# PSUM bank layout of the attention loop, and the mix stage rebuilt around the reference's head-major reshape, with folded loads of x and folded stores of the output

A Trainium2 kernel in raw Bass, reviewed for correctness before it was run.

## The reference

~~~python
import numpy as np
import jax
import jax.numpy as jnp
def _softmax(x, axis=-1):
    return jax.nn.softmax(x, axis=axis)
def _gelu(x):
    return jax.nn.gelu(x, approximate=True)
def _silu(x):
    return jax.nn.silu(x)
def _sigmoid(x):
    return jax.nn.sigmoid(x)
def _layernorm(x, axis=-1, eps=1e-05):
    m = jnp.mean(x, axis=axis, keepdims=True)
    v = jnp.var(x, axis=axis, keepdims=True)
    return (x - m) / jnp.sqrt(v + eps)
def _scatter_add(tgt, idx, src, axis=0):
    return tgt.at[idx].add(src)
def _segment_sum(src, seg, n):
    return jax.ops.segment_sum(src, seg, n)
kernel_name = 'mk_flamingo_gated_d1_seqx_r8_395466'
def setup_inputs(seed: int=0):
    np.random.seed(seed)
    _w = jnp.asarray
    def _rec_inputs():
        import jax
        import jax.numpy as jnp
        _rk = jax.random.key(seed)
        x = 7.22e-05 + 1 * jax.random.normal(jax.random.fold_in(_rk, 1), (8, 256, 128), jnp.float32)
        _lenS = 256 - jax.random.randint(jax.random.fold_in(_rk, 7), (8,), 0, max(1, 256 // 4) + 1, jnp.int32)
        _lenS2 = 1601 - jax.random.randint(jax.random.fold_in(_rk, 8), (8,), 0, max(1, 1601 // 4) + 1, jnp.int32)
        _ctx_1024P = jax.random.normal(jax.random.fold_in(_rk, 11), (8, 16, 128), jnp.float32)
        _ctx_1024c = jax.random.dirichlet(jax.random.fold_in(_rk, 511), 0.3 * jnp.ones((16,), jnp.float32), (8, 1601))
        _ctx_1024t = jnp.einsum('bsk,bkd->bsd', _ctx_1024c, _ctx_1024P)
        _ctx_1024t = _ctx_1024t * jax.lax.rsqrt(jnp.mean(jnp.square(_ctx_1024t)) + 1e-12) * 0.953939
        ctx_1024 = 4.13588e-05 + 0.999923 * (_ctx_1024t + 0.3 * jax.random.normal(jax.random.fold_in(_rk, 611), (8, 1601, 128), jnp.float32))
        _g = jax.random.normal(jax.random.fold_in(_rk, 9001), (2, 1), jnp.float32)
        _g = jnp.sign(_g) * jnp.maximum(jnp.abs(_g), 1.0) + (_g == 0) * 1.0
        g_xattn = _g[0]
        g_ffn = _g[1]
        return (x, ctx_1024, g_xattn, g_ffn)
    x, ctx_1024, g_xattn, g_ffn = _rec_inputs()
    def _L0_xattn_setup():
        import jax, jax.numpy as jnp
        import numpy as np
        B, L, S, D, H = (4, 256, 256, 128, 16)
        E = D // H
        key = jax.random.key(seed)
        ks = jax.random.split(key, 7)
        sc = 1.0 / np.sqrt(D)
        return {'q': jax.random.normal(ks[0], (B, L, D), dtype=jnp.float32), 'k': jax.random.normal(ks[1], (B, S, D), dtype=jnp.float32), 'v': jax.random.normal(ks[2], (B, S, D), dtype=jnp.float32), 'Wq': jax.random.normal(ks[3], (D, D), dtype=jnp.float32) * sc, 'bq': jnp.zeros((D,), dtype=jnp.float32), 'Wo': jax.random.normal(ks[4], (D, D), dtype=jnp.float32) * sc, 'bo': jnp.zeros((D,), dtype=jnp.float32)}
    _L0_xattn_all = _L0_xattn_setup()
    _L0_xattn_in = {k: v for k, v in _L0_xattn_all.items() if k in ('Wq', 'bq', 'Wo', 'bo')}
    del _L0_xattn_all
    def _L0_ffn_setup():
        import jax, jax.numpy as jnp
        import numpy as np
        H = 128
        I = 64
        E = 64
        G = 8
        TOPK_GROUP = 4
        K = 8
        I_SH = 128
        SCALE = 2.5
        def _route(x, router_w, e_bias):
            T = x.shape[0]
            scores = jax.nn.sigmoid(x.astype(jnp.float32) @ router_w.T.astype(jnp.float32))
            sfc = jax.lax.stop_gradient(scores) + e_bias[None, :]
            group_scores = jax.lax.top_k(sfc.reshape(T, G, E // G), 2)[0].sum(-1)
            _, gidx = jax.lax.top_k(group_scores, TOPK_GROUP)
            gmask = jax.nn.one_hot(gidx, G, dtype=sfc.dtype).sum(1)
            smask = jnp.repeat(gmask, E // G, axis=1)
            masked = jnp.where(smask > 0, sfc, 0.0)
            _, topk_idx = jax.lax.top_k(masked, K)
            w = jnp.take_along_axis(scores, topk_idx, axis=1)
            w = w / (w.sum(-1, keepdims=True) + 1e-20)
            return (topk_idx, w * SCALE)
        key = jax.random.key(seed)
        ks = jax.random.split(key, 9)
        s = 0.02
        return {'hidden_states': jax.random.normal(ks[0], (2, 128, H), jnp.float32), 'router_w': jax.random.normal(ks[1], (E, H), jnp.float32) * s, 'e_bias': jnp.zeros((E,), jnp.float32), 'Wg': jax.random.normal(ks[2], (E, H, I), jnp.float32) * s, 'Wu': jax.random.normal(ks[3], (E, H, I), jnp.float32) * s, 'Wd': jax.random.normal(ks[4], (E, I, H), jnp.float32) * s, 'SWg': jax.random.normal(ks[5], (H, I_SH), jnp.float32) * s, 'SWu': jax.random.normal(ks[6], (H, I_SH), jnp.float32) * s, 'SWd': jax.random.normal(ks[7], (I_SH, H), jnp.float32) * s}
    _L0_ffn_all = _L0_ffn_setup()
    _L0_ffn_in = {k: v for k, v in _L0_ffn_all.items() if k in ('router_w', 'e_bias', 'Wg', 'Wu', 'Wd', 'SWg', 'SWu', 'SWd')}
    del _L0_ffn_all
    return {'x': x, 'ctx_1024': ctx_1024, 'g_xattn': g_xattn, 'g_ffn': g_ffn, 'L0_xattn_Wq': _L0_xattn_in['Wq'], 'L0_xattn_bq': _L0_xattn_in['bq'], 'L0_xattn_Wo': _L0_xattn_in['Wo'], 'L0_xattn_bo': _L0_xattn_in['bo'], 'L0_ffn_router_w': _L0_ffn_in['router_w'], 'L0_ffn_e_bias': _L0_ffn_in['e_bias'], 'L0_ffn_Wg': _L0_ffn_in['Wg'], 'L0_ffn_Wu': _L0_ffn_in['Wu'], 'L0_ffn_Wd': _L0_ffn_in['Wd'], 'L0_ffn_SWg': _L0_ffn_in['SWg'], 'L0_ffn_SWu': _L0_ffn_in['SWu'], 'L0_ffn_SWd': _L0_ffn_in['SWd']}
def reference(x, ctx_1024, g_xattn, g_ffn, L0_xattn_Wq, L0_xattn_bq, L0_xattn_Wo, L0_xattn_bo, L0_ffn_router_w, L0_ffn_e_bias, L0_ffn_Wg, L0_ffn_Wu, L0_ffn_Wd, L0_ffn_SWg, L0_ffn_SWu, L0_ffn_SWd):
    import jax
    import jax.numpy as jnp
    def _L0_xattn_ref(q, k, v, Wq, bq, Wo, bo):
        import jax, jax.numpy as jnp
        import numpy as np
        B, L, S, D, H = (4, 256, 256, 128, 16)
        E = D // H
        b, l, _ = q.shape
        s = k.shape[1]
        qp = (q @ Wq.T + bq).reshape(b, l, H, E)
        kp = (k @ Wq.T + bq).reshape(b, s, H, E)
        vp = (v @ Wq.T + bq).reshape(b, s, H, E)
        scale = 1.0 / np.sqrt(E)
        scores = jnp.einsum('blhe,bshe->bhls', qp, kp)
        attn = jax.nn.softmax(scale * scores, axis=-1)
        out = jnp.einsum('bhls,bshd->blhd', attn, vp)
        out = jnp.transpose(out, (0, 2, 1, 3)).reshape(b, l, H * E)
        return out @ Wo.T + bo
    def _L0_ffn_ref(hidden_states, router_w, e_bias, Wg, Wu, Wd, SWg, SWu, SWd):
        import jax, jax.numpy as jnp
        import numpy as np
        H = 128
        I = 64
        E = 64
        G = 8
        TOPK_GROUP = 4
        K = 8
        I_SH = 128
        SCALE = 2.5
        def _route(x, router_w, e_bias):
            T = x.shape[0]
            scores = jax.nn.sigmoid(x.astype(jnp.float32) @ router_w.T.astype(jnp.float32))
            sfc = jax.lax.stop_gradient(scores) + e_bias[None, :]
            group_scores = jax.lax.top_k(sfc.reshape(T, G, E // G), 2)[0].sum(-1)
            _, gidx = jax.lax.top_k(group_scores, TOPK_GROUP)
            gmask = jax.nn.one_hot(gidx, G, dtype=sfc.dtype).sum(1)
            smask = jnp.repeat(gmask, E // G, axis=1)
            masked = jnp.where(smask > 0, sfc, 0.0)
            _, topk_idx = jax.lax.top_k(masked, K)
            w = jnp.take_along_axis(scores, topk_idx, axis=1)
            w = w / (w.sum(-1, keepdims=True) + 1e-20)
            return (topk_idx, w * SCALE)
        orig_shape = hidden_states.shape
        x = hidden_states.reshape(-1, orig_shape[-1])
        T = x.shape[0]
        topk_idx, topk_w = _route(x, router_w, e_bias)
        coef = jnp.zeros((T, E), topk_w.dtype).at[jnp.arange(T)[:, None], topk_idx].add(topk_w)
        g = jnp.einsum('th,ehi->tei', x, Wg)
        u = jnp.einsum('th,ehi->tei', x, Wu)
        h = jax.nn.silu(g) * u * coef[:, :, None]
        moe_out = jnp.einsum('tei,eih->th', h, Wd)
        shared = jax.nn.silu(x @ SWg) * (x @ SWu) @ SWd
        return (moe_out + shared).reshape(orig_shape)
    x = x + jnp.tanh(g_xattn[0]) * _L0_xattn_ref(_layernorm(x, axis=-1), ctx_1024, ctx_1024, L0_xattn_Wq, L0_xattn_bq, L0_xattn_Wo, L0_xattn_bo)
    x = x + jnp.tanh(g_ffn[0]) * _L0_ffn_ref(_layernorm(x, axis=-1), L0_ffn_router_w, L0_ffn_e_bias, L0_ffn_Wg, L0_ffn_Wu, L0_ffn_Wd, L0_ffn_SWg, L0_ffn_SWu, L0_ffn_SWd)
    return x
_drawn_inputs = setup_inputs
def setup_inputs(seed=0):
    import zlib
    import numpy as np
    out = dict(_drawn_inputs(seed))
    spreads = {'L0_xattn_bq': (0.0, 0.1), 'L0_xattn_bo': (0.0, 0.1), 'L0_ffn_e_bias': (0.0, 0.8)}
    factors = {'L0_ffn_router_w': 8.0,
     'L0_ffn_Wg': 8.0,
     'L0_ffn_Wu': 8.0,
     'L0_ffn_Wd': 8.0,
     'L0_ffn_SWg': 8.0,
     'L0_ffn_SWu': 8.0,
     'L0_ffn_SWd': 8.0}
    for name, (base, spread) in spreads.items():
        noise = np.random.default_rng([zlib.crc32(name.encode()), seed]).standard_normal(out[name].shape)
        drawn = base * np.exp(spread * noise) if base else spread * noise
        out[name] = jnp.asarray(drawn.astype(out[name].dtype))
    for name, factor in factors.items():
        out[name] = (out[name] * factor).astype(out[name].dtype)
    return out
~~~

## The kernel before

This version failed with a data race:

~~~text
PsumBankConflict: PSUM bank conflict (core 0): PE WRITE(ps) and the earlier DVE READ(ps) both use PSUM bank 6, partitions 0-31, and nothing orders them: the earlier instruction is DVE instruction #206 and engine PE is only synchronized with DVE instructions through #205. Two engines may not access one 2048-byte PSUM bank within the same 32-partition quadrant at the same time, reads included and whether or not their bytes overlap (here partitions 0-127 on DVE and 0-8 on PE): the bank is one single-ported RAM per partition and the hardware does not arbitrate. On trn2 the NEFF runs to completion and NRT reports TRAINIUM_NC_ERROR_TYPE_PSUM_COLLISION (NRT_EXEC_COMPLETED_WITH_ERR, code 1004), a colliding read can return corrupted data and a colliding Activation or DVE write is mostly dropped; measured for every pairing of a PE write, an Activation read or write and a DVE read or write in one block, clean across quadrants and across banks. Order the two with a semaphore wait, or put them on different banks. (neuron-cc's scheduler fences such pairs, in a pass concourse does not run; Tile serializes the accesses to each PSUM bank.)
Prior Instruction I-4250 : DVE TensorCopy out=[dt.float32@o_sb_set:R[DVE_tmp_4255][[8448, 128], [1, 256]]] in=[dt.float32@ps_set+3328:[[4096, 128], [1, 256]]]  update:S[out_free]++1
[cut]
~~~

Parts that the change does not touch are left out, as marked.

~~~python
from contextlib import ExitStack
import concourse.bass as bass
from concourse import mybir
F32 = mybir.dt.float32
F32R = mybir.dt.float32r
BF16 = mybir.dt.bfloat16
ALU = mybir.AluOpType
ACT = mybir.ActivationFunctionType
AX = mybir.AxisListType
P = 128
HEADS, E = 16, 8
QUAD = 4
EPS = 1e-5
ROUTE_SCALE = 2.5
TOPK_GROUP, TOPK, GROUPS = 4, 8, 8
PICKED = -3.0e38
FILLER = -1.0e38
SLOTS = [(0, 0, 0), (8, 0, 1), (16, 0, 2), (24, 1, 0), (40, 1, 1), (48, 2, 0)]
SHIFT_ROW, SHIFT_ROWS = 32, 2
SLOTS4 = 4
PROBS = 4
def build(nc, x, ctx, g_x, g_f, Wq, bq, Wo, bo, router_w, e_bias, Wg, Wu, Wd, SWg, SWu, SWd, out):
    B, L, D = x.shape
    S = ctx.shape[1]
    NE, _, I = Wg.shape
    T = B * L // P
    ST = -(-S // P)
    LAST = S - (ST - 1) * P
    CH = 4 * P
    SC = -(-S // CH)
    SPAD = ST * P
    NQ = B * HEADS // QUAD
    QPB = HEADS // QUAD
    SCALE = float(E) ** -0.5
    assert D == P and HEADS * E == P and L == 2 * P and QPB == SLOTS4 and ST % 2 == 1
    k_parts = nc.dram_tensor("k_parts", [3, B, P, SPAD], BF16).ap()
    q_parts = nc.dram_tensor("q_parts", [3, P, B * L], BF16).ap()
    with ExitStack() as top:
        def sb(name, shape, dt=F32, where=top):
            return where.enter_context(nc.sbuf_tensor(name, shape, dt))
        def sem(name):
            return top.enter_context(nc.semaphore(name))
        ps = top.enter_context(nc.psum_tensor("ps", [P, 8, CH], F32))
# ... lines 44 to 62 left out
def project(nc, v):
# ... lines 64 to 66 left out
    B, L, D, S, T, ST, LAST, CH, SC = (v[n] for n in ("B", "L", "D", "S", "T", "ST", "LAST", "CH", "SC"))
    k_parts, q_parts, NE = v["k_parts"], v["q_parts"], v["NE"]
    v_sb = v["v_sb"]
    with ExitStack() as local:
        def sb(name, shape, dt=F32):
            return local.enter_context(nc.sbuf_tensor(name, shape, dt))
# ... lines 73 to 108 left out
        with nc.Block() as block:
            @block.sync
            def _(sp):
                for i, w in enumerate((v["Wq"], v["Wo"])):
                    sp.dma_start(w_raw[:, i, :], w).then_inc(loaded_small, 16)
                sp.dma_start(w_raw[0:NE, 2, :], v["router_w"]).then_inc(loaded_small, 16)
                sp.dma_start(bq_col[:, :], v["bq"].rearrange("(p a) -> p a", a=1)).then_inc(loaded_small, 16)
                row = lambda a: a.rearrange("(a n) -> a n", a=1)
                sp.dma_start(bq_b[:, :], row(v["bq"]).to_broadcast((P, P))).then_inc(loaded_small, 16)
                sp.dma_start(v["bo_b"][:, :], row(v["bo"]).to_broadcast((P, P))).then_inc(loaded_small, 16)
                sp.dma_start(v["eb_b"][:, :], row(v["e_bias"]).to_broadcast((P, NE))).then_inc(loaded_small, 16)
                sp.dma_start(v["gates"][:, 0:1], row(v["g_x"]).to_broadcast((P, 1))).then_inc(loaded_small, 16)
                sp.dma_start(v["gates"][:, 1:2], row(v["g_f"]).to_broadcast((P, 1))).then_inc(loaded_small, 16)
                for n, (kind, b, c) in enumerate(chunks):
                    if kind == "q":
# ... lines 124 to 127 left out
                    if n >= 4:
                        sp.wait_ge(chunk_turned, n - 3)
                    whole = sum(1 for _, r in tiles(kind, c) if r == P)
                    first = c * CH
# ... lines 132 to 138 left out
            @block.gpsimd
            def _(pool):
                nc.gpsimd.memset(ident[:, :], 0.0).then_inc(ident_made, 1)
                pool.wait_ge(ident_made, 1)
                nc.gpsimd.affine_select(out=ident[:, :], in_=ident[:, :], compare_op=ALU.not_equal, fill=1.0,
                                        base=0, pattern=[[-1, P]], channel_multiplier=1).then_inc(ident_ready, 1)
                for n, (kind, b, c) in enumerate(chunks):
                    w, s = width(kind, c), n % 2
                    pool.wait_ge(part1, n + 1)
                    nc.gpsimd.tensor_tensor(rest[:, s, 0:w], full[:, s, 0:w], parts[:, s, 0, 0:w], ALU.subtract)\
                      .then_inc(rest1, 1)
                    pool.wait_ge(part2, n + 1)
                    nc.gpsimd.tensor_tensor(parts[:, s, 2, 0:w], rest[:, s, 0:w], parts[:, s, 1, 0:w], ALU.subtract)\
                      .then_inc(part3, 1)
                    pool.wait_ge(part3, n + 1)
                    if kind == "k":
                        to = k_parts[:, b, :, c * CH:c * CH + w]
                    else:
                        to = q_parts[:, :, c * CH:c * CH + w]
                    pool.dma_start(to.rearrange("t p s -> p t s"), parts[:, s, :, 0:w]).then_inc(parts_out[s], 16)
                for s in range(2):
                    pool.wait_ge(parts_out[s], 16 * len(range(s, len(chunks), 2)))
            @block.tensor
            def _(pe):
# ... lines 163 to 229 left out
            def _(dve):
                dve.wait_ge(loaded_small, 9 * 16)
                values = 0
                for n, (kind, b, c) in enumerate(chunks):
                    w, s = width(kind, c), n % 2
                    if n == 4:
                        dve.wait_ge(loaded_x, 16)
                        for t in range(T):
                            nc.vector.bn_stats(stats[:, t, :], x_sb[:, t, :]).then_inc(stat_done, 1)
                        for t in range(T):
                            dve.wait_ge(stat_done, t + 1)
# ... lines 241 to 243 left out
                    if n == 12:
# ... lines 245 to 247 left out
                        for t in range(T):
                            nc.vector.tensor_scalar(xn[:, t, :], x_sb[:, t, :], moments[:, t, 0:1], rstd[:, t:t + 1],
                                                    ALU.subtract, ALU.mult).then_inc(xn_ready, 1)
                    dve.wait_ge(k_done, n + 1)
                    if n >= 2:
# ... lines 253 to 255 left out
                    if kind == "k":
# ... lines 257 to 264 left out
                        if whole < len(tiles(kind, c)):
                            last = nc.vector.tensor_tensor(v_sb[0:LAST, b, ST - 1, :],
                                                           ps[0:LAST, 4 + s, whole * P:(whole + 1) * P],
                                                           bq_b[0:LAST, :], ALU.add)
                        last.then_inc(v_saved, 1)
def attend(nc, v):
    sem, ps, ident, o_sb, v_sb = v["sem"], v["ps"], v["ident"], v["o_sb"], v["v_sb"]
    B, L, S, ST, LAST, CH, SC, NQ, SCALE = (v[n] for n in ("B", "L", "S", "ST", "LAST", "CH", "SC", "NQ", "SCALE"))
    k_parts, q_parts, SPAD = v["k_parts"], v["q_parts"], v["SPAD"]
    LT = L // P
    MAXES = QUAD * LT * SC
    BM, BO, BT = 4, 6, 7
    TURN_AT, TURN_CHUNKS = 3, 10
    LOADS = 2 * 2 * len(SLOTS) * 16
    with ExitStack() as local:
        def sb(name, shape, dt=F32):
            return local.enter_context(nc.sbuf_tensor(name, shape, dt))
        kst = sb("kst", [P, SLOTS4, 2, SPAD], BF16)
        qst = sb("qst", [P, SLOTS4, 2, 2 * L], BF16)
        probs = sb("probs", [P, PROBS, 2, 2 * L])
        vq = sb("vq", [P, 2, ST, QUAD, E + 1])
        mx = sb("mx", [P, LT * QUAD, SC])
        negm = sb("negm", [P, LT * QUAD])
        negm1 = sb("negm1", [P, LT * QUAD], BF16)
        MP = 64 + SHIFT_ROW + SHIFT_ROWS
        mpad = sb("mpad", [P, LT, 2, P])
        zeroed, ones_set, quad_loaded = sem("zeroed"), sem("ones_set"), [sem(f"quad_loaded{s}") for s in range(SLOTS4)]
        max_scored, max_free = sem("max_scored"), sem("max_free")
        max_taken, max_split, max_first = sem("max_taken"), sem("max_split"), sem("max_first")
        negmax_ready, negmax_turned, shift_placed = sem("negmax_ready"), sem("negmax_turned"), sem("shift_placed")
        shift_cleared, v_placed = sem("shift_cleared"), sem("v_placed")
        scores_ready, probs_ready, probs_free, out_free = (
            sem("scores_ready"), sem("probs_ready"), sem("probs_free"), sem("out_free"))
        def rows(t):
            return LAST if t == ST - 1 else P
        def chunk_list(t):
            return range(MAXES * t // ST, MAXES * (t + 1) // ST)
        with nc.Block() as block:
            @block.sync
            def _(sp):
                def load(b, i):
                    for base, kp, qp in SLOTS:
                        for j in range(2):
                            r = 64 * j + base
                            kd = k_parts[kp, b if isinstance(b, int) else bass.ds(b, 1), :, 0:S]
                            if not isinstance(b, int):
                                kd = kd.rearrange("a p s -> (a p) s")
                            kd = kd.rearrange("(h e) s -> e h s", e=E)[:, QUAD * i + j:QUAD * i + j + 3:2, :]
                            sp.dma_start(kst[r:r + E, i, :, 0:S], kd).then_inc(quad_loaded[i], 16)
                            at = b * L
                            qd = q_parts[qp, :, at:at + L] if isinstance(b, int) else q_parts[qp, :, bass.ds(at, L)]
                            qd = qd.rearrange("(h e) l -> e h l", e=E)[:, QUAD * i + j:QUAD * i + j + 3:2, :]
                            sp.dma_start(qst[r:r + E, i, :, j * L:(j + 1) * L], qd).then_inc(quad_loaded[i], 16)
                sp.wait_ge(ones_set, 2)
                for i in range(SLOTS4):
                    load(0, i)
                with sp.Fori(1, B) as b:
                    for i in range(SLOTS4):
                        sp.wait_ge(out_free, SLOTS4 * b + i - 1)
                        load(b, i)
            @block.gpsimd
            def _(pool):
                nc.gpsimd.memset(kst[:, :, :, :], 0.0).then_inc(zeroed, 1)
                nc.gpsimd.memset(vq[:, :, :, :, :], 1.0).then_inc(zeroed, 1)
                pool.wait_ge(zeroed, 3)
                for j in range(2):
                    r = 64 * j + SHIFT_ROW
                    nc.gpsimd.memset(kst[r:r + SHIFT_ROWS, :, :, :], 1.0).then_inc(ones_set, 1)
                pool.wait_ge(ones_set, 2)
                with pool.Fori(0, B) as b:
                    for i in range(SLOTS4):
                        q = SLOTS4 * b + i
                        pool.wait_ge(out_free, q + 1)
                        src = v_sb[:, bass.ds(b, 1), :, QUAD * E * i:QUAD * E * (i + 1)]\
                            .rearrange("p a t (g e) -> p (a t) g e", e=E)
                        nc.gpsimd.tensor_copy(vq[:, i % 2, 0:ST - 1, :, 0:E], src[:, 0:ST - 1, :, :])
                        nc.gpsimd.tensor_copy(vq[0:LAST, i % 2, ST - 1, :, 0:E], src[0:LAST, ST - 1, :, :])\
                          .then_inc(v_placed, 1)
                        pool.wait_ge(v_placed, q + 1)
                        for j in range(2):
                            r = 64 * j + SHIFT_ROW
                            nc.gpsimd.memset(qst[r:r + SHIFT_ROWS, (i + 2) % SLOTS4, :, :], 0.0)\
                              .then_inc(shift_cleared, 1)
                        pool.wait_ge(shift_cleared, 2 * q + 2)
            @block.tensor
            def _(pe):
                def max_chunk(b, i, k):
                    c, g, lt = k % SC, (k // SC) % QUAD, k // (SC * QUAD)
                    p, j = g // 2, g % 2
                    w = min(CH, S - c * CH)
                    done = MAXES * (SLOTS4 * b + i) + k
                    pe.wait_ge(max_free, done + 1)
                    nc.tensor.matmul(ps[:, BM + k % 2, 0:w],
                                     qst[:, i, p, j * L + lt * P:j * L + (lt + 1) * P],
                                     kst[:, i, p, c * CH:c * CH + w], start=True, stop=True).then_inc(max_scored, 1)
                def turn_maxima(q):
                    pe.wait_ge(negmax_ready, q + 1)
                    for p in range(2):
                        for lt in range(LT):
                            last = nc.tensor.transpose(ps[:, BT, p * L + lt * P:p * L + (lt + 1) * P],
                                                       mpad[:, lt, p, :], ident[:, :])
                    last.then_inc(negmax_turned, 1)
                def score(b, i, t):
                    n = ST * (SLOTS4 * b + i) + t
                    s = (i + t) % 2
                    if t == 0:
                        pe.wait_ge(shift_placed, 2 * (SLOTS4 * b + i) + 2)
                    if not (isinstance(n, int) and n < 2):
                        pe.wait_ge(probs_ready, n - 1)
                    m = rows(t)
                    for p in range(2):
                        last = nc.tensor.matmul(ps[0:m, 2 * s + p, :], kst[:, i, p, t * P:t * P + m],
                                                qst[:, i, p, :], start=True, stop=True)
                    last.then_inc(scores_ready, 1)
                def weigh(b, i, t):
                    q = SLOTS4 * b + i
                    n = ST * q + t
                    if t == 0:
                        pe.wait_ge(v_placed, q + 1)
                        pe.wait_ge(out_free, q + 1)
                    pe.wait_ge(probs_ready, n + 1)
                    m = rows(t)
                    for g in range(QUAD):
                        p, j = g // 2, g % 2
                        last = nc.tensor.matmul(ps[32 * g:32 * g + E + 1, BO, (i % 2) * L:(i % 2 + 1) * L],
                                                vq[0:m, i % 2, t, g, :],
                                                probs[0:m, (i * ST + t) % PROBS, p, j * L:(j + 1) * L],
                                                start=(t == 0), stop=(t == ST - 1))
                    last.then_inc(probs_free, 1)
                def batch(b, last_batch):
                    for i in range(SLOTS4):
                        for t in range(ST):
                            i2, t2 = (i, t + 2) if t + 2 < ST else (i + 1, t + 2 - ST)
                            if i2 < SLOTS4:
                                score(b, i2, t2)
                            elif not last_batch:
                                score(b + 1, 0, t2)
                            bm, im = (b, i + 2) if i + 2 < SLOTS4 else (b + 1, i + 2 - SLOTS4)
                            if not (last_batch and i + 2 >= SLOTS4):
                                if t == 0:
                                    pe.wait_ge(quad_loaded[im], LOADS * (bm + 1))
                                    pe.wait_ge(shift_cleared, 2 * (SLOTS4 * b + i) + 2)
                                for k in chunk_list(t):
                                    max_chunk(bm, im, k)
                            if t == TURN_AT and not (last_batch and i + 1 >= SLOTS4):
                                turn_maxima(SLOTS4 * b + i + 1)
                            weigh(b, i, t)
                pe.sem_inc(max_free, 2)
                pe.sem_inc(probs_free, PROBS)
                for i in range(2):
                    pe.wait_ge(quad_loaded[i], LOADS)
                    for k in range(MAXES):
                        if i == 1 and k == TURN_CHUNKS:
                            turn_maxima(0)
                        max_chunk(0, i, k)
                score(0, 0, 0)
                score(0, 0, 1)
                with pe.Fori(0, B - 1) as b:
                    batch(b, False)
                batch(B - 1, True)
            @block.scalar
            def _(act):
                with act.Fori(0, B) as b:
                    for i in range(SLOTS4):
                        for t in range(ST):
                            n = ST * (SLOTS4 * b + i) + t
                            m, s = rows(t), (i + t) % 2
                            act.wait_ge(scores_ready, n + 1)
                            act.wait_ge(probs_free, n + 1)
                            nc.scalar.activation(probs[0:m, (i * ST + t) % PROBS, :, :], ps[0:m, 2 * s:2 * s + 2, :],
                                                 ACT.Exp, scale=SCALE).then_inc(probs_ready, 1)
            @block.vector
            def _(dve):
                nc.vector.memset(qst[:, :, :, :], 0.0).then_inc(zeroed, 1)
                nc.vector.memset(mpad[:, :, :, :], 0.0).then_inc(max_split, 1)
                nc.vector.memset(ps[:, BO, :], 0.0).then_inc(out_free, 1)
                maxpad = mpad[:, :, :, :].rearrange("m l p (j c) -> m (l p) j c", j=2)
                def take(b, i, k):
                    w = min(CH, S - (k % SC) * CH)
                    done = MAXES * (SLOTS4 * b + i) + k
                    dve.wait_ge(max_scored, done + 1)
                    nc.vector.reduce_max(mx[:, k // SC, k % SC:k % SC + 1], ps[:, BM + k % 2, 0:w], AX.X)\
                       .then_inc(max_free, 1)
                def negate(q):
                    dve.wait_ge(max_free, 2 + MAXES * (q + 1))
                    if not (isinstance(q, int) and q < 1):
                        dve.wait_ge(negmax_turned, q)
                    nc.vector.tensor_reduce(negm[:, :], mx[:, :, :], AX.X, ALU.max, negate=True).then_inc(max_taken, 1)
                    dve.wait_ge(max_taken, q + 1)
                    nc.vector.tensor_copy(negm1[:, :], negm[:, :]).then_inc(max_first, 1)
# ... lines 455 to 461 left out
                def place(q, i):
                    dve.wait_ge(negmax_turned, q + 1)
                    for j in range(2):
                        r = 64 * j + SHIFT_ROW
                        nc.vector.tensor_copy(qst[r:r + SHIFT_ROWS, i, :, j * L:(j + 1) * L],
                                              ps[r:r + SHIFT_ROWS, BT, :].rearrange("r (p l) -> r p l", p=2))\
                           .then_inc(shift_placed, 1)
                def save(q, parity):
                    dve.wait_ge(probs_free, PROBS + ST * q)
                    dst = o_sb[:, q:q + 1, :] if isinstance(q, int) else o_sb[:, bass.ds(q, 1), :]
                    nc.vector.tensor_copy(dst.rearrange("p a l -> p (a l)"), ps[:, BO, parity * L:(parity + 1) * L])\
                       .then_inc(out_free, 1)
                def batch(b, last_batch):
                    for i in range(SLOTS4):
                        q = SLOTS4 * b + i
                        maxima = not (last_batch and i + 2 >= SLOTS4)
                        bm, im = (b, i + 2) if i + 2 < SLOTS4 else (b + 1, i + 2 - SLOTS4)
                        for k in range(MAXES):
                            if k == TURN_CHUNKS:
                                save(q, (i + 1) % 2)
                                if not (last_batch and i + 1 >= SLOTS4):
                                    place(q + 1, (i + 1) % SLOTS4)
                            if maxima:
                                take(bm, im, k)
                        if maxima:
                            negate(SLOTS4 * bm + im)
                for k in range(MAXES):
                    take(0, 0, k)
                negate(0)
# ... lines 491 to 499 left out
def mix_and_experts(nc, v):
    sem, ps, ident, o_sb, x_sb = v["sem"], v["ps"], v["ident"], v["o_sb"], v["x_sb"]
    B, L, D, T, CH, NE, I, QPB = (v[n] for n in ("B", "L", "D", "T", "CH", "NE", "I", "QPB"))
    stats, moments, rstd, tanh_g = v["stats"], v["moments"], v["rstd"], v["tanh_g"]
    woT, rwT, bo_b, eb_b = v["woT"], v["rwT"], v["bo_b"], v["eb_b"]
    LT = L // P
    UNITS = NE * I // P
    ALLU = UNITS + 1
    NC = B * L // CH
    GROUP = NE // GROUPS
    STAGE = 8
    with ExitStack() as local:
        def sb(name, shape, dt=F32):
            return local.enter_context(nc.sbuf_tensor(name, shape, dt))
        den = sb("den", [P, 2, HEADS])
        attn = sb("attn", [P, 2, P])
        attnT = sb("attnT", [P, 2, P])
        proj = sb("proj", [P, 2, P])
        room = o_sb[:, :, :].rearrange("p q l -> p (q l)")
        xn = room[:, 0:T * D].rearrange("p (t d) -> p t d", d=D)
        xnT = room[:, T * D:2 * T * D]
        xr = sb("xr", [P, 2, B * L], F32R)
# ... lines 522 to 542 left out
        res = sb("res", [P, CH])
        turned_o, den_done, attn_ready, attn_turned, attnT_ready, projected = (
            sem(n) for n in ("turned_o", "den_done", "attn_ready", "attn_turned", "attnT_ready", "projected"))
        biased, mixed, stat2, mean2, var2, std2, rstd2, xn2_ready = (
            sem(n) for n in ("biased", "mixed", "stat2", "mean2", "var2", "std2", "rstd2", "xn2_ready"))
        xn_turned, xnT_ready, logits_ready, scores_done, xr_hi, xr_ready = (
            sem(n) for n in ("xn_turned", "xnT_ready", "logits_ready", "scores_done", "xr_hi", "xr_ready"))
        w_loaded = [sem(f"w_loaded{s}") for s in range(2)]
        wd_loaded, w_cut_hi, w_cut, sel_zero, sel_made, sel_ready = (
            sem(n) for n in ("wd_loaded", "w_cut_hi", "w_cut", "sel_zero", "sel_made", "sel_ready"))
        route, coef_ready, coef_turned, coefT_ready = (
            sem(n) for n in ("route", "coef_ready", "coef_turned", "coefT_ready"))
        g_done, act_done, u_done, gu_done, h_done, unit_free = (
            sem(n) for n in ("g_done", "act_done", "u_done", "gu_done", "h_done", "unit_free"))
        down_done, y_done, y_saved, y_turned, res_ready = (
            sem(n) for n in ("down_done", "y_done", "y_saved", "y_turned", "res_ready"))
        out_sent = sem("out_sent")
        stages = []
        for which, (W, SW) in enumerate(((v["Wg"], v["SWg"]), (v["Wu"], v["SWu"]))):
            for u in range(0, UNITS, 4):
                stages.append((which, u, 4, W[2 * u:2 * u + 8, :, :].rearrange("e h i -> h e i")))
            stages.append((which, UNITS, 1, SW))
        with nc.Block() as block:
            @block.sync
            def _(sp):
                for n, (_, _, k, src) in enumerate(stages):
                    if n >= 2:
                        sp.wait_ge(w_cut, n - 1)
                    dst = stage[:, n % 2, 0:k * P]
                    if k > 1:
                        dst = dst.rearrange("h (e i) -> h e i", i=I)
                    sp.dma_start(dst, src).then_inc(w_loaded[n % 2], 16)
            @block.gpsimd
            def _(pool):
                pool.dma_start(wd_sb[:, 0:UNITS, :], v["Wd"].rearrange("(u a) i h -> (a i) u h", a=2))\
                    .then_inc(wd_loaded, 16)
                pool.dma_start(wd_sb[:, UNITS, :], v["SWd"]).then_inc(wd_loaded, 16)
                for n in range(UNITS // 4):
                    if n >= 1:
                        pool.wait_ge(sel_ready, n)
                    nc.gpsimd.memset(sel0[:, :, :], 0.0).then_inc(sel_zero, 1)
                    pool.wait_ge(sel_zero, n + 1)
                    for half in range(2):
                        rows = sel0[half * NE:(half + 1) * NE, :, :]
                        last = nc.gpsimd.affine_select(
                            out=rows.rearrange("e u (a i) -> e u a i", a=2), in_=rows.rearrange("e u (a i) -> e u a i", a=2),
                            compare_op=ALU.not_equal, fill=1.0, base=-8 * n,
                            pattern=[[-2, 4], [-1, 2], [0, I]], channel_multiplier=1)
                    last.then_inc(sel_made, 1)
                pool.wait_ge(wd_loaded, 32)
            @block.tensor
            def _(pe):
                for t in range(T):
                    b, lt = t // LT, t % LT
                    if t >= 2:
                        pe.wait_ge(attn_ready, t - 1)
                    for i in range(QPB):
                        last = nc.tensor.transpose(ps[:, t % 2, i * P:(i + 1) * P],
                                                   o_sb[:, QPB * b + i + 1, lt * P:(lt + 1) * P], ident[:, :])
                    last.then_inc(turned_o, 1)
                    if t >= 1:
                        mix_turn(nc, pe, t - 1, ps, attn, ident, attn_ready, attnT_ready, attn_turned)
                    if t >= 2:
                        mix_project(nc, pe, t - 2, ps, attnT, woT, attnT_ready, biased, projected)
                mix_turn(nc, pe, T - 1, ps, attn, ident, attn_ready, attnT_ready, attn_turned)
                for t in (T - 2, T - 1):
                    mix_project(nc, pe, t, ps, attnT, woT, attnT_ready, biased, projected)
                for c in range(NC):
                    pe.wait_ge(xn2_ready, 4 * c + 4)
                    if c >= 2:
                        pe.wait_ge(xnT_ready, c - 1)
                    for i in range(4):
                        last = nc.tensor.transpose(ps[:, c % 2, i * P:(i + 1) * P], xn[:, 4 * c + i, :], ident[:, :])
                    last.then_inc(xn_turned, 1)
                    if c >= 1:
                        router(nc, pe, c - 1, ps, xnT, rwT, NE, xnT_ready, logits_ready)
                router(nc, pe, NC - 1, ps, xnT, rwT, NE, xnT_ready, logits_ready)
                for t in range(T):
                    pe.wait_ge(coef_ready, t + 1)
                    if t >= 2:
                        pe.wait_ge(coefT_ready, t - 1)
                    nc.tensor.transpose(ps[:, t % 2, 0:P], cr[:, t % 2, :, :].rearrange("p a e -> p (a e)"), ident[:, :])\
                      .then_inc(coef_turned, 1)
            @block.scalar
            def _(act):
                for t in range(T):
                    act.wait_ge(attn_turned, t + 1)
                    if t >= 2:
                        act.wait_ge(projected, t - 1)
                    nc.scalar.activation(attnT[:, t % 2, :], ps[:, 2 + t % 2, 0:P], ACT.Copy).then_inc(attnT_ready, 1)
                act.wait_ge(var2, 1)
                nc.scalar.activation(rstd[:, :], rstd[:, :], ACT.Sqrt).then_inc(std2, 1)
# ... lines 635 to 648 left out
            def _(dve):
# ... lines 650 to 657 left out
                    lo = wgu[which][:, 1, u:u + k, :].rearrange("h u c -> h (u c)")
                    nc.vector.tensor_copy(hi, stage[:, n % 2, 0:k * P]).then_inc(w_cut_hi, 1)
                    dve.wait_ge(w_cut_hi, n + 1)
                    nc.vector.tensor_tensor(lo, stage[:, n % 2, 0:k * P], hi.bitcast(F32), ALU.subtract)\
                       .then_inc(w_cut, 1)
                dve.wait_ge(v["tanh_done"], 1)
                for t in range(T):
                    b, lt = t // LT, t % LT
                    o = ps[:, t % 2, :].rearrange("p (h c) -> p h c", c=32)
                    dve.wait_ge(turned_o, t + 1)
                    nc.vector.reciprocal(den[:, t % 2, :], o[:, :, E]).then_inc(den_done, 1)
                    if t >= 1:
                        finish_mix(nc, dve, t - 1, v, ps, proj, projected, biased, mixed)
                    dve.wait_ge(den_done, t + 1)
                    if t >= 2:
                        dve.wait_ge(attn_turned, t - 1)
                    d3 = den[:, t % 2, :].rearrange("p (h a) -> p h a", a=1).to_broadcast((P, HEADS, E))
                    nc.vector.tensor_tensor(attn[:, t % 2, :].rearrange("p (h e) -> p h e", e=E), o[:, :, 0:E], d3,
                                            ALU.mult).then_inc(attn_ready, 1)
                    cut_weights()
                finish_mix(nc, dve, T - 1, v, ps, proj, projected, biased, mixed)
                for t in range(T):
                    dve.wait_ge(mixed, t + 1)
                    nc.vector.bn_stats(stats[:, t, :], x_sb[:, t, :]).then_inc(stat2, 1)
                for t in range(T):
                    dve.wait_ge(stat2, t + 1)
                    nc.vector.bn_aggr(moments[:, t, :], stats[:, t, :]).then_inc(mean2, 1)
# ... lines 685 to 689 left out
                for t in range(T):
                    nc.vector.tensor_scalar(xn[:, t, :], x_sb[:, t, :], moments[:, t, 0:1], rstd[:, t:t + 1],
                                            ALU.subtract, ALU.mult).then_inc(xn2_ready, 1)
                for _ in range(len(stages) - T):
                    cut_weights()
# ... lines 695 to 769 left out
        BG, BU, BC, BY, BYT = 0, 2, 4, 6, 7
        with nc.Block() as block:
# ... lines 772 to 813 left out
            def _(dve):
                with dve.Fori(0, NC) as c:
                    for k in range(ALLU):
# ... lines 817 to 823 left out
                        if k < UNITS:
                            nc.vector.tensor_tensor(gu[:, s, :], ps[:, BU + s, :], gact[:, s, :], ALU.mult)\
                               .then_inc(gu_done, 1)
                            dve.wait_ge(gu_done, UNITS * c + k + 1)
                            nc.vector.tensor_tensor(h[:, s, :], ps[:, BC + s, :], gu[:, s, :], ALU.mult)\
                               .then_inc(h_done, 1)
                        else:
                            nc.vector.tensor_tensor(h[:, s, :], ps[:, BU + s, :], gact[:, s, :], ALU.mult)\
                               .then_inc(h_done, 1)
                        dve.wait_ge(h_done, u + 1)
                        dve.sem_inc(unit_free, 1)
                    dve.wait_ge(y_turned, c + 1)
                    dve.wait_ge(out_sent, 16 * c + 16)
                    nc.vector.scalar_tensor_tensor(
                        res[:, :], ps[:, BYT, :], tanh_g[:, 1:2],
                        x_sb[:, bass.ds(4 * c, 4), :].rearrange("p t d -> p (t d)"), ALU.mult, ALU.add)\
                       .then_inc(res_ready, 1)
            @block.sync
            def _(sp):
                sp.sem_inc(out_sent, 16)
                flat = v["out"].rearrange("b l d -> (b l) d")
                with sp.Fori(0, NC) as c:
                    sp.wait_ge(res_ready, c + 1)
                    sp.dma_start(flat[bass.ds(c * CH, CH), :].rearrange("(t p) d -> p t d", p=P),
                                 res[:, :].rearrange("p (t d) -> p t d", d=D)).then_inc(out_sent, 16)
                sp.wait_ge(out_sent, 16 * (NC + 1))
def mix_turn(nc, pe, t, ps, attn, ident, attn_ready, attnT_ready, attn_turned):
    pe.wait_ge(attn_ready, t + 1)
    if t >= 2:
        pe.wait_ge(attnT_ready, t - 1)
    nc.tensor.transpose(ps[:, 2 + t % 2, 0:P], attn[:, t % 2, :], ident[:, :]).then_inc(attn_turned, 1)
def mix_project(nc, pe, t, ps, attnT, woT, attnT_ready, biased, projected):
    pe.wait_ge(attnT_ready, t + 1)
    if t >= 2:
        pe.wait_ge(biased, t - 1)
    nc.tensor.matmul(ps[:, 4 + t % 2, 0:P], attnT[:, t % 2, :], woT[:, :], start=True, stop=True).then_inc(projected, 1)
def finish_mix(nc, dve, t, v, ps, proj, projected, biased, mixed):
    dve.wait_ge(projected, t + 1)
    if t >= 2:
        dve.wait_ge(mixed, t - 1)
    nc.vector.tensor_tensor(proj[:, t % 2, :], ps[:, 4 + t % 2, 0:P], v["bo_b"][:, :], ALU.add).then_inc(biased, 1)
    dve.wait_ge(biased, t + 1)
    nc.vector.scalar_tensor_tensor(v["x_sb"][:, t, :], proj[:, t % 2, :], v["tanh_g"][:, 0:1], v["x_sb"][:, t, :],
                                   ALU.mult, ALU.add).then_inc(mixed, 1)
def router(nc, pe, c, ps, xnT, rwT, NE, xnT_ready, logits_ready):
    pe.wait_ge(xnT_ready, c + 1)
# ... lines 870 to 875 left out
_INS = ['x', 'ctx_1024', 'g_xattn', 'g_ffn', 'L0_xattn_Wq', 'L0_xattn_bq', 'L0_xattn_Wo', 'L0_xattn_bo',
        'L0_ffn_router_w', 'L0_ffn_e_bias', 'L0_ffn_Wg', 'L0_ffn_Wu', 'L0_ffn_Wd', 'L0_ffn_SWg', 'L0_ffn_SWu',
        'L0_ffn_SWd']
def kernel(**inputs):
# ... lines 880 to 885 left out
    for name in _INS:
        a = _np.ascontiguousarray(inputs[name])
        arrays[f"in_{name}"] = a
        args.append(nc.dram_tensor(f"in_{name}", a.shape, _mybir.dt.from_np(a.dtype), kind="ExternalInput").ap())
    out = nc.dram_tensor("out_0", inputs['x'].shape, F32, kind="ExternalOutput").ap()
# ... lines 891 to 894 left out
~~~

## The change

The attention block gives each parity of quad outputs its own PSUM bank. The transposed maxima move into one of the two max-chunk banks, at a fixed point between chunks, with extra waits around that use. The mix stage now gathers attention outputs in the order of the reference's transpose-then-reshape, where row `h*16 + l//16` holds 16 consecutive queries of one head. To match that token order, x is reloaded in a folded layout before the residual add, and the result is stored through the same folding.

~~~diff
--- before.py
+++ after.py
@@ -272,10 +272,12 @@
     B, L, S, ST, LAST, CH, SC, NQ, SCALE = (v[n] for n in ("B", "L", "S", "ST", "LAST", "CH", "SC", "NQ", "SCALE"))
     k_parts, q_parts, SPAD = v["k_parts"], v["q_parts"], v["SPAD"]
     LT = L // P
     MAXES = QUAD * LT * SC
-    BM, BO, BT = 4, 6, 7
-    TURN_AT, TURN_CHUNKS = 3, 10
+    BM, BO = 4, 6
+    TURN_AT = 3
+    TURN_CHUNKS = MAXES * (TURN_AT + 1) // ST
+    BT = BM + TURN_CHUNKS % 2
     LOADS = 2 * 2 * len(SLOTS) * 16
     with ExitStack() as local:
         def sb(name, shape, dt=F32):
             return local.enter_context(nc.sbuf_tensor(name, shape, dt))
@@ -291,9 +293,9 @@
         zeroed, ones_set, quad_loaded = sem("zeroed"), sem("ones_set"), [sem(f"quad_loaded{s}") for s in range(SLOTS4)]
         max_scored, max_free = sem("max_scored"), sem("max_free")
         max_taken, max_split, max_first = sem("max_taken"), sem("max_split"), sem("max_first")
         negmax_ready, negmax_turned, shift_placed = sem("negmax_ready"), sem("negmax_turned"), sem("shift_placed")
-        shift_cleared, v_placed = sem("shift_cleared"), sem("v_placed")
+        shift_cleared, v_placed, v_settled = sem("shift_cleared"), sem("v_placed"), sem("v_settled")
         scores_ready, probs_ready, probs_free, out_free = (
             sem("scores_ready"), sem("probs_ready"), sem("probs_free"), sem("out_free"))
         def rows(t):
             return LAST if t == ST - 1 else P
@@ -340,8 +342,9 @@
                         nc.gpsimd.tensor_copy(vq[:, i % 2, 0:ST - 1, :, 0:E], src[:, 0:ST - 1, :, :])
                         nc.gpsimd.tensor_copy(vq[0:LAST, i % 2, ST - 1, :, 0:E], src[0:LAST, ST - 1, :, :])\
                           .then_inc(v_placed, 1)
                         pool.wait_ge(v_placed, q + 1)
+                        pool.sem_inc(v_settled, 1)
                         for j in range(2):
                             r = 64 * j + SHIFT_ROW
                             nc.gpsimd.memset(qst[r:r + SHIFT_ROWS, (i + 2) % SLOTS4, :, :], 0.0)\
                               .then_inc(shift_cleared, 1)
@@ -352,14 +355,18 @@
                     c, g, lt = k % SC, (k // SC) % QUAD, k // (SC * QUAD)
                     p, j = g // 2, g % 2
                     w = min(CH, S - c * CH)
                     done = MAXES * (SLOTS4 * b + i) + k
+                    if k == TURN_CHUNKS and not (isinstance(b, int) and b == 0 and i == 0):
+                        pe.wait_ge(shift_placed, 2 * (SLOTS4 * b + i - 1) + 2)
                     pe.wait_ge(max_free, done + 1)
                     nc.tensor.matmul(ps[:, BM + k % 2, 0:w],
                                      qst[:, i, p, j * L + lt * P:j * L + (lt + 1) * P],
                                      kst[:, i, p, c * CH:c * CH + w], start=True, stop=True).then_inc(max_scored, 1)
-                def turn_maxima(q):
+                def turn_maxima(q, next_follows=True):
                     pe.wait_ge(negmax_ready, q + 1)
+                    if next_follows:
+                        pe.wait_ge(max_free, MAXES * (q + 1) + TURN_CHUNKS + 1)
                     for p in range(2):
                         for lt in range(LT):
                             last = nc.tensor.transpose(ps[:, BT, p * L + lt * P:p * L + (lt + 1) * P],
                                                        mpad[:, lt, p, :], ident[:, :])
@@ -385,9 +392,9 @@
                     pe.wait_ge(probs_ready, n + 1)
                     m = rows(t)
                     for g in range(QUAD):
                         p, j = g // 2, g % 2
-                        last = nc.tensor.matmul(ps[32 * g:32 * g + E + 1, BO, (i % 2) * L:(i % 2 + 1) * L],
+                        last = nc.tensor.matmul(ps[32 * g:32 * g + E + 1, BO + i % 2, 0:L],
                                                 vq[0:m, i % 2, t, g, :],
                                                 probs[0:m, (i * ST + t) % PROBS, p, j * L:(j + 1) * L],
                                                 start=(t == 0), stop=(t == ST - 1))
                     last.then_inc(probs_free, 1)
@@ -406,9 +413,9 @@
                                     pe.wait_ge(shift_cleared, 2 * (SLOTS4 * b + i) + 2)
                                 for k in chunk_list(t):
                                     max_chunk(bm, im, k)
                             if t == TURN_AT and not (last_batch and i + 1 >= SLOTS4):
-                                turn_maxima(SLOTS4 * b + i + 1)
+                                turn_maxima(SLOTS4 * b + i + 1, not (last_batch and i + 2 >= SLOTS4))
                             weigh(b, i, t)
                 pe.sem_inc(max_free, 2)
                 pe.sem_inc(probs_free, PROBS)
                 for i in range(2):
@@ -436,9 +443,9 @@
             @block.vector
             def _(dve):
                 nc.vector.memset(qst[:, :, :, :], 0.0).then_inc(zeroed, 1)
                 nc.vector.memset(mpad[:, :, :, :], 0.0).then_inc(max_split, 1)
-                nc.vector.memset(ps[:, BO, :], 0.0).then_inc(out_free, 1)
+                nc.vector.memset(ps[:, BO:BO + 2, :], 0.0).then_inc(out_free, 1)
                 maxpad = mpad[:, :, :, :].rearrange("m l p (j c) -> m (l p) j c", j=2)
                 def take(b, i, k):
                     w = min(CH, S - (k % SC) * CH)
                     done = MAXES * (SLOTS4 * b + i) + k
@@ -468,9 +475,9 @@
                            .then_inc(shift_placed, 1)
                 def save(q, parity):
                     dve.wait_ge(probs_free, PROBS + ST * q)
                     dst = o_sb[:, q:q + 1, :] if isinstance(q, int) else o_sb[:, bass.ds(q, 1), :]
-                    nc.vector.tensor_copy(dst.rearrange("p a l -> p (a l)"), ps[:, BO, parity * L:(parity + 1) * L])\
+                    nc.vector.tensor_copy(dst.rearrange("p a l -> p (a l)"), ps[:, BO + parity, 0:L])\
                        .then_inc(out_free, 1)
                 def batch(b, last_batch):
                     for i in range(SLOTS4):
                         q = SLOTS4 * b + i
@@ -511,9 +518,9 @@
     with ExitStack() as local:
         def sb(name, shape, dt=F32):
             return local.enter_context(nc.sbuf_tensor(name, shape, dt))
         den = sb("den", [P, 2, HEADS])
-        attn = sb("attn", [P, 2, P])
+        attn = sb("attn", [P, 2, QUAD, P])
         attnT = sb("attnT", [P, 2, P])
         proj = sb("proj", [P, 2, P])
         room = o_sb[:, :, :].rearrange("p q l -> p (q l)")
         xn = room[:, 0:T * D].rearrange("p (t d) -> p t d", d=D)
@@ -555,17 +562,22 @@
         g_done, act_done, u_done, gu_done, h_done, unit_free = (
             sem(n) for n in ("g_done", "act_done", "u_done", "gu_done", "h_done", "unit_free"))
         down_done, y_done, y_saved, y_turned, res_ready = (
             sem(n) for n in ("down_done", "y_done", "y_saved", "y_turned", "res_ready"))
-        out_sent = sem("out_sent")
+        out_sent, x_loaded = sem("out_sent"), sem("x_loaded")
+        queries = o_sb[:, :, :].rearrange("p q (a m) -> p q a m", m=P // E)
+        folded = lambda a: a.rearrange("(c two) (i g a) d -> c (two i) g a d", two=2, g=QUAD, a=P // E)
         stages = []
         for which, (W, SW) in enumerate(((v["Wg"], v["SWg"]), (v["Wu"], v["SWu"]))):
             for u in range(0, UNITS, 4):
                 stages.append((which, u, 4, W[2 * u:2 * u + 8, :, :].rearrange("e h i -> h e i")))
             stages.append((which, UNITS, 1, SW))
         with nc.Block() as block:
             @block.sync
             def _(sp):
+                for c in range(NC):
+                    for g in range(QUAD):
+                        sp.dma_start(x_sb[:, 4 * c + g, :], folded(v["x"])[c, :, g, :, :]).then_inc(x_loaded, 16)
                 for n, (_, _, k, src) in enumerate(stages):
                     if n >= 2:
                         sp.wait_ge(w_cut, n - 1)
                     dst = stage[:, n % 2, 0:k * P]
@@ -592,22 +604,25 @@
                 pool.wait_ge(wd_loaded, 32)
             @block.tensor
             def _(pe):
                 for t in range(T):
-                    b, lt = t // LT, t % LT
                     if t >= 2:
                         pe.wait_ge(attn_ready, t - 1)
-                    for i in range(QPB):
-                        last = nc.tensor.transpose(ps[:, t % 2, i * P:(i + 1) * P],
-                                                   o_sb[:, QPB * b + i + 1, lt * P:(lt + 1) * P], ident[:, :])
+                    for n in range(4):
+                        m = t % 4 * 4 + n
+                        last = nc.tensor.transpose(
+                            ps[:, t % 2, n * P:(n + 1) * P],
+                            queries[:, 8 * (t // 4) + 1:8 * (t // 4) + 9, :, m], ident[:, :])
                     last.then_inc(turned_o, 1)
-                    if t >= 1:
-                        mix_turn(nc, pe, t - 1, ps, attn, ident, attn_ready, attnT_ready, attn_turned)
-                    if t >= 2:
-                        mix_project(nc, pe, t - 2, ps, attnT, woT, attnT_ready, biased, projected)
-                mix_turn(nc, pe, T - 1, ps, attn, ident, attn_ready, attnT_ready, attn_turned)
-                for t in (T - 2, T - 1):
-                    mix_project(nc, pe, t, ps, attnT, woT, attnT_ready, biased, projected)
+                    if t % 4 == 3 and t > 4:
+                        for u in range(t - 7, t - 3):
+                            mix_turn(nc, pe, u, ps, attn, ident, attn_ready, attnT_ready, attn_turned)
+                            if u >= 1:
+                                mix_project(nc, pe, u - 1, ps, attnT, woT, attnT_ready, biased, projected)
+                for u in range(T - 4, T):
+                    mix_turn(nc, pe, u, ps, attn, ident, attn_ready, attnT_ready, attn_turned)
+                    mix_project(nc, pe, u - 1, ps, attnT, woT, attnT_ready, biased, projected)
+                mix_project(nc, pe, T - 1, ps, attnT, woT, attnT_ready, biased, projected)
                 for c in range(NC):
                     pe.wait_ge(xn2_ready, 4 * c + 4)
                     if c >= 2:
                         pe.wait_ge(xnT_ready, c - 1)
@@ -660,23 +675,27 @@
                     dve.wait_ge(w_cut_hi, n + 1)
                     nc.vector.tensor_tensor(lo, stage[:, n % 2, 0:k * P], hi.bitcast(F32), ALU.subtract)\
                        .then_inc(w_cut, 1)
                 dve.wait_ge(v["tanh_done"], 1)
-                for t in range(T):
-                    b, lt = t // LT, t % LT
+                dve.wait_ge(x_loaded, 16 * T)
+                for t in range(T):
                     o = ps[:, t % 2, :].rearrange("p (h c) -> p h c", c=32)
                     dve.wait_ge(turned_o, t + 1)
                     nc.vector.reciprocal(den[:, t % 2, :], o[:, :, E]).then_inc(den_done, 1)
-                    if t >= 1:
-                        finish_mix(nc, dve, t - 1, v, ps, proj, projected, biased, mixed)
                     dve.wait_ge(den_done, t + 1)
-                    if t >= 2:
-                        dve.wait_ge(attn_turned, t - 1)
+                    if t >= 8 and t % 4 == 0:
+                        dve.wait_ge(attn_turned, t - 4)
                     d3 = den[:, t % 2, :].rearrange("p (h a) -> p h a", a=1).to_broadcast((P, HEADS, E))
-                    nc.vector.tensor_tensor(attn[:, t % 2, :].rearrange("p (h e) -> p h e", e=E), o[:, :, 0:E], d3,
-                                            ALU.mult).then_inc(attn_ready, 1)
+                    at = attn[:, t // 4 % 2, :, t % 4 * 32:(t % 4 + 1) * 32].rearrange("p g (m e) -> p m g e", e=E)
+                    nc.vector.tensor_tensor(at, o[:, :, 0:E].rearrange("p (m g) e -> p m g e", g=QUAD),
+                                            d3.rearrange("p (m g) e -> p m g e", g=QUAD), ALU.mult)\
+                       .then_inc(attn_ready, 1)
                     cut_weights()
-                finish_mix(nc, dve, T - 1, v, ps, proj, projected, biased, mixed)
+                    if t % 4 == 3 and t > 4:
+                        for u in range(max(t - 8, 0), t - 4):
+                            finish_mix(nc, dve, u, v, ps, proj, projected, biased, mixed)
+                for u in range(T - 5, T):
+                    finish_mix(nc, dve, u, v, ps, proj, projected, biased, mixed)
                 for t in range(T):
                     dve.wait_ge(mixed, t + 1)
                     nc.vector.bn_stats(stats[:, t, :], x_sb[:, t, :]).then_inc(stat2, 1)
                 for t in range(T):
@@ -832,27 +851,28 @@
                                .then_inc(h_done, 1)
                         dve.wait_ge(h_done, u + 1)
                         dve.sem_inc(unit_free, 1)
                     dve.wait_ge(y_turned, c + 1)
-                    dve.wait_ge(out_sent, 16 * c + 16)
+                    dve.wait_ge(out_sent, 16 * QUAD * (c + 1))
                     nc.vector.scalar_tensor_tensor(
                         res[:, :], ps[:, BYT, :], tanh_g[:, 1:2],
                         x_sb[:, bass.ds(4 * c, 4), :].rearrange("p t d -> p (t d)"), ALU.mult, ALU.add)\
                        .then_inc(res_ready, 1)
             @block.sync
             def _(sp):
-                sp.sem_inc(out_sent, 16)
+                sp.sem_inc(out_sent, 16 * QUAD)
                 flat = v["out"].rearrange("b l d -> (b l) d")
                 with sp.Fori(0, NC) as c:
                     sp.wait_ge(res_ready, c + 1)
-                    sp.dma_start(flat[bass.ds(c * CH, CH), :].rearrange("(t p) d -> p t d", p=P),
-                                 res[:, :].rearrange("p (t d) -> p t d", d=D)).then_inc(out_sent, 16)
-                sp.wait_ge(out_sent, 16 * (NC + 1))
+                    for g in range(QUAD):
+                        rows = flat[bass.ds(c * CH, CH), :].rearrange("(i g a) d -> i g a d", g=QUAD, a=P // E)
+                        sp.dma_start(rows[:, g, :, :], res[:, g * D:(g + 1) * D]).then_inc(out_sent, 16)
+                sp.wait_ge(out_sent, 16 * QUAD * (NC + 1))
 def mix_turn(nc, pe, t, ps, attn, ident, attn_ready, attnT_ready, attn_turned):
-    pe.wait_ge(attn_ready, t + 1)
+    pe.wait_ge(attn_ready, 4 * (t // 4) + 4)
     if t >= 2:
         pe.wait_ge(attnT_ready, t - 1)
-    nc.tensor.transpose(ps[:, 2 + t % 2, 0:P], attn[:, t % 2, :], ident[:, :]).then_inc(attn_turned, 1)
+    nc.tensor.transpose(ps[:, 2 + t % 2, 0:P], attn[:, t // 4 % 2, t % 4, :], ident[:, :]).then_inc(attn_turned, 1)
 def mix_project(nc, pe, t, ps, attnT, woT, attnT_ready, biased, projected):
     pe.wait_ge(attnT_ready, t + 1)
     if t >= 2:
         pe.wait_ge(biased, t - 1)
~~~

## The check

The check is the build for the chip, then a run in the instruction-level simulator with its race detector on. The run must end, and the outputs must be finite and agree with the reference within bounds. The ways it can end:

A. it passes
B. a data race: two accesses to the same memory (SBUF, PSUM or DRAM) that nothing orders, a PSUM bank conflict among them
C. a semaphore race: a wait that different increments can meet, or an increment or clear that is not ordered with a wait and can change what the wait sees
D. deadlock or hang: instructions wait on each other for ever, whether the build finds the cycle, the simulator stops, or the run times out
E. NaN or inf turns up in an output or on the way
F. wrong values: finite, but they differ from the reference by more than the check allows
G. a read of memory that was never written or still holds another tile's data, or an access out of bounds
H. the build refuses the kernel: no space, an operand or instruction that the hardware rules do not allow, or a check of the builder such as low-precision accumulation
I. the chip stops the program with an error

## The review, before the run

Sizes: ST=13, LAST=65, SC=4, MAXES=32, NQ=32, T=16, NC=4. `TURN_CHUNKS` is 32*4//13 = 9 and BT is bank 5. Scores use banks 0-3, maxima 4-5, outputs 6-7.

**Output banks.** `weigh` for quad q writes bank 6+q%2, and `save(q)` reads the other parity. Before reusing a bank, PE waits `out_free >= q+1`, which means `save(q-1)` has read quad q-2. The memset now covers both banks, so the dummy `save(0)` and unused rows read zeros. The reported conflict is closed.

**Bank 5 shared by chunks and transposes.** `chunk_list(3)` ends at chunk 8, so the turn falls before chunk 9 in both the batch and the prologue. Chunk 7 was the last user of bank 5. The wait `MAXES*(q+1)+TURN_CHUNKS+1`, with `max_free` starting at 2, proves chunk 7 was taken. Chunk 9 waits `shift_placed >= 2*q+2`, after both `place(q)` copies. For q=31 no chunks follow, and `negmax_ready >= 32` comes after every take and after `place(30)`.

**Deadlock around the turn.** DVE takes chunks 0-8, then saves and places, then takes 9. PE needs only take 7 before turning. The unseen DVE prologue must place at `TURN_CHUNKS`; a literal 10 would hang, but the PE prologue already uses the name.

**`v_settled`.** It is incremented and never waited on. `weigh` still waits on `v_placed`, attached to the second Pool copy. Harmless.

**Fold.** The reference flattens (h, l, e), so row = h*16 + l//16 and column = (l%16)*8 + e. The transpose of `queries[:, 8c+1:8c+9, :, m]` puts (two, i, a) on partitions and 32g+e on columns. `at` places it at tile g, column m*8+e. Tile 4c+g, partition (two, i, a), is token (2c+two, 64i+16g+a). Both `folded` and the output `rows` name that token. The `(two i)` merge is legal: 32768 = 4*8192.

**Mix schedule.**
- PE runs turns 0-3, 4-7 and 8-11 at t=7, 11 and 15, then 12-15; projections trail by one and end with 15.
- DVE finishes 0-2, 3-6, 7-10, then 11-15, so each tile once.
- At t=7 project(2) needs `biased >= 1`, which `finish_mix(0)` supplies after project(0); later groups repeat this without a cycle.
- `attn` slot reuse at t=8 and t=12 waits `attn_turned >= 4` and `>= 8`.
- Banks 0/1, 2/3 and 4/5 are released by `attn_ready`, `attnT_ready` and `biased`.

**DMA counts.** Sixteen x loads give 256, which is `16 * T`. DVE waits for the full total before any residual add. Output: 64 initially and 64 per trip, waited as 64*(c+1), final 320 = 64*5. `res` is not overwritten in flight. Block boundaries already order `o_sb` without semaphores, and the x_sb overwrite relies on the same.

**Operand shapes.** The normalising multiply has three free dimensions, which the Trainium skill's page on DVE scalar operands allows for `tensor_tensor`, and only one PSUM input, as its PSUM page requires. The transpose input is [128, 8, 16], a uniform step of 16 elements.

**Least trust.** `sp.dma_start(x_sb[:, 4 * c + g, :], folded(...))` pairs [128,128] with [8,16,128], and the store does the same. Element order agrees, and the skill's DMA page chooses the engine count from both sides' slowest dimensions separately, so unequal shapes look admissible; a strict builder check would refuse them. The three-dimensional transpose input carries a smaller risk of the same kind. `attn` grows by 3 KiB per partition, against about 208 KiB usable.

**Numerics.** Scores use six bf16 part products, and weights and values stay fp32. A routing near-tie remains a small risk. The unchanged expert block is partly unseen.

A 0.63, B 0.08, C 0.02, D 0.03, E 0.01, F 0.08, G 0.02, H 0.12, I 0.01
Forecast: A.

## The result

The version passed the check.

## Why

**The output banks decide the earlier failure.** The error names a DVE `TensorCopy` into `o_sb_set` from `ps_set+3328`. 3328 is 6*512 + 256, the second half of bank 6, so this is `save` with parity 1. The PE write on partitions 0-8 fits the nine rows of `weigh` with g = 0. The old code put both parities in halves of one bank, while `pe.wait_ge(out_free, q + 1)` proves only that `save(q - 1)` has finished. `save(q)`, which empties quad q-1, could still run beside `weigh` for quad q. Disjoint columns do not help, because a conflict is judged by bank and quadrant.

Now `weigh` writes `BO + i % 2` and `save` reads `BO + parity`, the other bank. The next quad to write the bank that `save(q)` reads is q+1, and it waits for `out_free >= q + 2`, which includes that save. The same semaphore values that were too weak for one bank are enough for two.

**Bank 5 is shared between chunks and transposes.** The second output bank took bank 7, so the transposes moved. With ST = 13 and MAXES = 32, `TURN_CHUNKS` is 9 and `BT` is 5.
- Chunk 7 is the bank's last user before the turn. `max_free` starts at 2, so its take brings the count to 32*(q+1) + 10, exactly `MAXES * (q + 1) + TURN_CHUNKS + 1`. One less would prove only chunk 6 and leave PE and DVE unordered on bank 5.
- Chunk 9 is the next user. It waits for `shift_placed` at 2q + 2, after both copies of `place(q)`.
- For q = 31 no chunks follow. Without `next_follows` the wait would be for 1034, but `max_free` ends at 2 + 1024 = 1026, so PE would wait for ever.

**The mix order.** The reference makes row h*16 + l//16 and column (l%16)*8 + e. The slice `queries[:, 8 * (t // 4) + 1:8 * (t // 4) + 9, :, m]` and the view `at` give that row and column. `folded` and the output `rows` use the same (two, i, a) partitions and the same tile 4c + g. If only the store had been folded, the residual would meet the wrong tokens; if only the x load had been, right sums would be stored at the wrong rows. The old mix kept query order, which by reading does not match the reference. The race stopped that version first, so its values were never compared: not run.

**Complete groups before the turn.** Each tile of `attn` needs four DVE writes, so `mix_turn` waits for `4 * (t // 4) + 4`. Earlier groups are already covered when PE reaches them: its transpose waits have shown 6, 10 and 14 against needs of 4, 8 and 12. The last group needs 16, where those waits show only 14. The rest is covered indirectly: before turn 12, PE has run projection 9, which waits for `biased >= 8`; `finish_mix(7)` gives that, and DVE runs it after the multiply of t = 15. The new wait states the need directly, while the old `t + 1` would lean on that schedule for tiles 12 to 14. That form is not run.

**Counts of DMA.** Sixteen loads of x give 256, which is `16 * T`. `out_sent` starts at 64 and gains 64 per trip; DVE waits for 64*(c+1), and the final wait is 320. Leaving the start at 16 would block DVE before its first `res`.

**What stays unsettled.** The DVE prologue of `attend` and parts of the expert block are left out; the pass shows only that they agree with the printed lines. The bank change and the fold came in one version, so no run isolates either. `v_settled` has no waiter in the changed lines and would prove nothing beyond `v_placed`, on which `weigh` waits. The margin of the numerical comparison is not printed.

## On a chip

No chip run is shown. The Trainium skill's ScalarE page, "ScalarE: Activation LUTs", says `Exp` and `Sqrt` come from tables that are not fp32-exact, and nothing shown says that the simulator reproduces them bit for bit, so a routing near-tie could fall differently on a chip. The printed waits order the bank accesses traced above whatever the engine speeds.

## The review in hindsight

The forecast was right, and the deciding step was the count on bank 5: chunk 7 as the last user, `max_free` starting at 2, and chunk 9 held behind both copies of `place(q)`. Just as important was treating q = 31 separately, where the ordinary wait could never be met. The fold was worked out on all sides: the reference row, the transposed columns, the x load and the store.

One real gap remains. The mix schedule covers slot reuse in `attn` and the release of the banks, but never says what makes the four strips of a tile complete before PE turns it. The changed line `pe.wait_ge(attn_ready, 4 * (t // 4) + 4)` asks for that directly. By count, waits that PE has already passed cover every group here, the last one only through `biased` and the order of DVE's work. It deserved a count.

The review also did not remark that the old mix order disagreed with the reference, which explains why the fold is there at all.

The places it trusted least, the DMA with [128,128] against [8,16,128] and the transpose input with two free dimensions, were both accepted by the build. Its remark on the left-out DVE prologue was an inference from the PE side, and the pass is consistent with it.

## What to carry to other kernels

When two engines use halves of one PSUM bank in turn, check order by bank and quadrant, as the Trainium skill's page "PSUM — Partial Sum Buffer" rules; disjoint columns are not enough. When a bank gets a second kind of use, count the last user before it and the first user after it, then do the last trip separately, where the usual next user never comes. When a consumer starts to need several producer steps, raise its wait to the full group and test the final group, since earlier ones may be covered by other waits. A version stopped by a race has not had its values compared, so check its layout against the reference as well.
